# Pacing of the pool queue's indirect key/value row gathers in the attention layer's main path

A Trainium2 kernel in raw Bass, reviewed for correctness before it was run.

## The reference

~~~python
import numpy as np
import jax
import jax.numpy as jnp
def _softmax(x, axis=-1):
    return jax.nn.softmax(x, axis=axis)
def _gelu(x):
    return jax.nn.gelu(x, approximate=True)
def _silu(x):
    return jax.nn.silu(x)
def _sigmoid(x):
    return jax.nn.sigmoid(x)
def _layernorm(x, axis=-1, eps=1e-05):
    m = jnp.mean(x, axis=axis, keepdims=True)
    v = jnp.var(x, axis=axis, keepdims=True)
    return (x - m) / jnp.sqrt(v + eps)
def _scatter_add(tgt, idx, src, axis=0):
    return tgt.at[idx].add(src)
def _segment_sum(src, seg, n):
    return jax.ops.segment_sum(src, seg, n)
kernel_name = 'mk_gnn_resnorm_d4_gnn_r32_14f152'
def setup_inputs(seed: int=0):
    np.random.seed(seed)
    _w = jnp.asarray
    def _rec_inputs():
        import jax
        import jax.numpy as jnp
        _gk = jax.random.key(seed)
        x = -0.0001006 + 1 * jax.random.normal(jax.random.fold_in(_gk, 1), (3125, 96), jnp.float32)
        _s = jax.random.randint(jax.random.fold_in(_gk, 2), (50000,), 0, 3125, jnp.int32)
        _d = jax.random.randint(jax.random.fold_in(_gk, 3), (50000,), 0, 3125, jnp.int32)
        _loop = jnp.arange(3125, dtype=jnp.int32)
        src = jnp.concatenate([_s, _d, _loop])
        dst = jnp.concatenate([_d, _s, _loop])
        _o = jnp.argsort(dst, stable=True)
        src = src[_o]
        dst = dst[_o]
        edge_attr_96 = 5.93493e-05 + 1.00006 * jax.random.normal(jax.random.fold_in(_gk, 12), (103125, 96), jnp.float32)
        return (x, src, dst, edge_attr_96)
    x, src, dst, edge_attr_96 = _rec_inputs()
    def _L0_gnn_setup():
        import jax, jax.numpy as jnp
        import numpy as np
        N_NODES = 50000
        N_EDGES = 25000
        D = 96
        key = jax.random.key(seed)
        k_x, k_src, k_dst, k_ws, k_wn = jax.random.split(key, 5)
        x = jax.random.normal(k_x, (N_NODES, D), dtype=jnp.float32)
        src = jax.random.randint(k_src, (N_EDGES,), 0, N_NODES, dtype=jnp.int32)
        dst = jax.random.randint(k_dst, (N_EDGES,), 0, N_NODES, dtype=jnp.int32)
        W_self = jax.random.normal(k_ws, (D, D), dtype=jnp.float32) / np.sqrt(D)
        W_neigh = jax.random.normal(k_wn, (D, D), dtype=jnp.float32) / np.sqrt(D)
        b = jnp.zeros((D,), dtype=jnp.float32)
        return {'x': x, 'src': src, 'dst': dst, 'W_self': W_self, 'W_neigh': W_neigh, 'b': b}
    _L0_gnn_all = _L0_gnn_setup()
    _L0_gnn_in = {k: v for k, v in _L0_gnn_all.items() if k in ('W_self', 'W_neigh', 'b')}
    del _L0_gnn_all
    def _L1_gnn_setup():
        import jax, jax.numpy as jnp
        import numpy as np
        N_NODES = 50000
        N_EDGES = 25000
        IN_DIM = 96
        NUM_HEADS = 8
        HEAD_DIM = IN_DIM // NUM_HEADS
        key = jax.random.key(seed)
        ks = jax.random.split(key, 11)
        s = 1.0 / np.sqrt(IN_DIM)
        return {'x': jax.random.normal(ks[0], (N_NODES, IN_DIM), dtype=jnp.float32), 'edge_index': jax.random.randint(ks[1], (2, N_EDGES), 0, N_NODES, dtype=jnp.int64), 'edge_attr': jax.random.normal(ks[2], (N_EDGES, IN_DIM), dtype=jnp.float32), 'Wq': jax.random.normal(ks[3], (IN_DIM, IN_DIM), dtype=jnp.float32) * s, 'bq': jax.random.normal(ks[4], (IN_DIM,), dtype=jnp.float32) * s, 'Wk': jax.random.normal(ks[5], (IN_DIM, IN_DIM), dtype=jnp.float32) * s, 'bk': jax.random.normal(ks[6], (IN_DIM,), dtype=jnp.float32) * s, 'We': jax.random.normal(ks[7], (IN_DIM, IN_DIM), dtype=jnp.float32) * s, 'be': jax.random.normal(ks[8], (IN_DIM,), dtype=jnp.float32) * s, 'Wv': jax.random.normal(ks[9], (IN_DIM, IN_DIM), dtype=jnp.float32) * s, 'bv': jax.random.normal(ks[10], (IN_DIM,), dtype=jnp.float32) * s}
    _L1_gnn_all = _L1_gnn_setup()
    _L1_gnn_in = {k: v for k, v in _L1_gnn_all.items() if k in ('Wq', 'bq', 'Wk', 'bk', 'We', 'be', 'Wv', 'bv')}
    del _L1_gnn_all
    def _L2_gnn_setup():
        import jax, jax.numpy as jnp
        import numpy as np
        N_NODES = 50000
        N_EDGES = 25000
        IN_FEATS = 96
        OUT_FEATS = 96
        key = jax.random.key(seed)
        k1, k2, k3, k4, k5 = jax.random.split(key, 5)
        feat = jax.random.normal(k1, (N_NODES, IN_FEATS), dtype=jnp.float32)
        weight = jax.random.normal(k2, (IN_FEATS, OUT_FEATS), dtype=jnp.float32) * 0.05
        bias = jax.random.normal(k3, (OUT_FEATS,), dtype=jnp.float32) * 0.05
        src = jax.random.randint(k4, (N_EDGES,), 0, N_NODES, dtype=jnp.int64 if jax.config.jax_enable_x64 else jnp.int32)
        dst = jax.random.randint(k5, (N_EDGES,), 0, N_NODES, dtype=jnp.int64 if jax.config.jax_enable_x64 else jnp.int32)
        return {'feat': feat, 'weight': weight, 'bias': bias, 'src': src, 'dst': dst}
    _L2_gnn_all = _L2_gnn_setup()
    _L2_gnn_in = {k: v for k, v in _L2_gnn_all.items() if k in ('weight', 'bias')}
    del _L2_gnn_all
    def _L3_gnn_setup():
        import jax, jax.numpy as jnp
        import numpy as np
        N_NODES = 50000
        N_EDGES = 25000
        D_IN = 96
        D_OUT = 96
        key = jax.random.key(seed)
        k1, k2, k3, k4, k5, k6 = jax.random.split(key, 6)
        x = jax.random.normal(k1, (N_NODES, D_IN), dtype=jnp.float32)
        edge_index = jax.random.randint(k2, (2, N_EDGES), 0, N_NODES, dtype=jnp.int32)
        W_lin = jax.random.normal(k3, (D_OUT, D_IN), dtype=jnp.float32) * 0.1
        b_lin = jax.random.normal(k4, (D_OUT,), dtype=jnp.float32) * 0.1
        W_root = jax.random.normal(k5, (D_OUT, D_IN), dtype=jnp.float32) * 0.1
        b_root = jax.random.normal(k6, (D_OUT,), dtype=jnp.float32) * 0.1
        return {'x': x, 'edge_index': edge_index, 'W_lin': W_lin, 'b_lin': b_lin, 'W_root': W_root, 'b_root': b_root}
    _L3_gnn_all = _L3_gnn_setup()
    _L3_gnn_in = {k: v for k, v in _L3_gnn_all.items() if k in ('W_lin', 'b_lin', 'W_root', 'b_root')}
    del _L3_gnn_all
    return {'x': x, 'src': src, 'dst': dst, 'edge_attr_96': edge_attr_96, 'L0_gnn_W_self': _L0_gnn_in['W_self'], 'L0_gnn_W_neigh': _L0_gnn_in['W_neigh'], 'L0_gnn_b': _L0_gnn_in['b'], 'L1_gnn_Wq': _L1_gnn_in['Wq'], 'L1_gnn_bq': _L1_gnn_in['bq'], 'L1_gnn_Wk': _L1_gnn_in['Wk'], 'L1_gnn_bk': _L1_gnn_in['bk'], 'L1_gnn_We': _L1_gnn_in['We'], 'L1_gnn_be': _L1_gnn_in['be'], 'L1_gnn_Wv': _L1_gnn_in['Wv'], 'L1_gnn_bv': _L1_gnn_in['bv'], 'L2_gnn_weight': _L2_gnn_in['weight'], 'L2_gnn_bias': _L2_gnn_in['bias'], 'L3_gnn_W_lin': _L3_gnn_in['W_lin'], 'L3_gnn_b_lin': _L3_gnn_in['b_lin'], 'L3_gnn_W_root': _L3_gnn_in['W_root'], 'L3_gnn_b_root': _L3_gnn_in['b_root']}
def reference(x, src, dst, edge_attr_96, L0_gnn_W_self, L0_gnn_W_neigh, L0_gnn_b, L1_gnn_Wq, L1_gnn_bq, L1_gnn_Wk, L1_gnn_bk, L1_gnn_We, L1_gnn_be, L1_gnn_Wv, L1_gnn_bv, L2_gnn_weight, L2_gnn_bias, L3_gnn_W_lin, L3_gnn_b_lin, L3_gnn_W_root, L3_gnn_b_root):
    import jax
    import jax.numpy as jnp
    def _L0_gnn_ref(x, src, dst, W_self, W_neigh, b):
        import jax, jax.numpy as jnp
        import numpy as np
        N_NODES = 50000
        N_EDGES = 25000
        D = 96
        n = x.shape[0]
        msg = x[src]
        neigh_sum = jax.ops.segment_sum(msg, dst, num_segments=n)
        deg = jax.ops.segment_sum(jnp.ones(src.shape, x.dtype), dst, num_segments=n)
        h_neigh = neigh_sum / jnp.maximum(deg, 1.0)[:, None]
        return x @ W_self + h_neigh @ W_neigh + b
    def _L1_gnn_ref(x, edge_index, edge_attr, Wq, bq, Wk, bk, We, be, Wv, bv):
        import jax, jax.numpy as jnp
        import numpy as np
        N_NODES = 50000
        N_EDGES = 25000
        IN_DIM = 96
        NUM_HEADS = 8
        HEAD_DIM = IN_DIM // NUM_HEADS
        N = x.shape[0]
        H, D = (NUM_HEADS, HEAD_DIM)
        Q_h = (x @ Wq + bq).reshape(N, H, D)
        K_h = (x @ Wk + bk).reshape(N, H, D)
        V_h = (x @ Wv + bv).reshape(N, H, D)
        E = (edge_attr @ We + be).reshape(-1, H, D)
        src_idx = edge_index[0]
        dst_idx = edge_index[1]
        src = K_h[src_idx]
        dest = Q_h[dst_idx]
        score = src * dest / jnp.sqrt(jnp.asarray(D, x.dtype))
        score = score * E
        score = jnp.exp(jnp.clip(score.sum(-1, keepdims=True), -5.0, 5.0))
        msg = V_h[src_idx] * score
        wV = jax.ops.segment_sum(msg, dst_idx, num_segments=N)
        Z = jax.ops.segment_sum(score, dst_idx, num_segments=N)
        h_out = wV / (Z + 1e-06)
        return h_out.reshape(N, H * D)
    def _L2_gnn_ref(feat, weight, bias, src, dst):
        import jax, jax.numpy as jnp
        import numpy as np
        N_NODES = 50000
        N_EDGES = 25000
        IN_FEATS = 96
        OUT_FEATS = 96
        N = feat.shape[0]
        ones = jnp.ones(src.shape, dtype=feat.dtype)
        out_deg = jnp.clip(jax.ops.segment_sum(ones, src, num_segments=N), 1.0)
        in_deg = jnp.clip(jax.ops.segment_sum(ones, dst, num_segments=N), 1.0)
        feat_n = feat * (out_deg ** (-0.5))[:, None]
        agg = jax.ops.segment_sum(feat_n[src], dst, num_segments=N)
        rst = agg @ weight
        rst = rst * (in_deg ** (-0.5))[:, None]
        return rst + bias
    def _L3_gnn_ref(x, edge_index, W_lin, b_lin, W_root, b_root):
        import jax, jax.numpy as jnp
        import numpy as np
        N_NODES = 50000
        N_EDGES = 25000
        D_IN = 96
        D_OUT = 96
        src, dst = (edge_index[0], edge_index[1])
        n = x.shape[0]
        deg = jax.ops.segment_sum(jnp.ones(src.shape[0], dtype=x.dtype), dst, num_segments=n)
        dinv = jax.lax.rsqrt(jnp.maximum(deg, 1.0))
        norm = dinv[src] * dinv[dst]
        h = x @ W_lin.T + b_lin
        msgs = h[src] * norm[:, None]
        agg = jax.ops.segment_sum(msgs, dst, num_segments=n)
        out = agg + x @ W_root.T + b_root
        return jax.nn.relu(out)
    edge_index = jnp.stack([src, dst])
    x = _layernorm(x + _L0_gnn_ref(x, src, dst, L0_gnn_W_self, L0_gnn_W_neigh, L0_gnn_b), axis=-1)
    x = _layernorm(x + _L1_gnn_ref(x, edge_index, edge_attr_96, L1_gnn_Wq, L1_gnn_bq, L1_gnn_Wk, L1_gnn_bk, L1_gnn_We, L1_gnn_be, L1_gnn_Wv, L1_gnn_bv), axis=-1)
    x = _layernorm(x + _L2_gnn_ref(x, L2_gnn_weight, L2_gnn_bias, src, dst), axis=-1)
    x = _layernorm(x + _L3_gnn_ref(x, edge_index, L3_gnn_W_lin, L3_gnn_b_lin, L3_gnn_W_root, L3_gnn_b_root), axis=-1)
    return x
_drawn_inputs = setup_inputs
def setup_inputs(seed=0):
    import zlib
    import numpy as np
    out = dict(_drawn_inputs(seed))
    spreads = {'L0_gnn_b': (0.0, 0.1)}
    factors = {}
    for name, (base, spread) in spreads.items():
        noise = np.random.default_rng([zlib.crc32(name.encode()), seed]).standard_normal(out[name].shape)
        drawn = base * np.exp(spread * noise) if base else spread * noise
        out[name] = jnp.asarray(drawn.astype(out[name].dtype))
    for name, factor in factors.items():
        out[name] = (out[name] * factor).astype(out[name].dtype)
    return out
~~~

## The kernel before

This version passed the check below.

Parts that the change does not touch are left out, as marked.

~~~python
import concourse.bass as bass
from concourse import mybir
from contextlib import ExitStack
import math
def residual_gnn_kernel(nc, x_in, src_in, dst_in, ea_in, w_self, w_neigh, w_kvq, w_edge, w_gcn, w_lin_root, out, n_nodes, n_edges):
    fp32, bf16, i32 = mybir.dt.float32, mybir.dt.bfloat16, mybir.dt.int32
    fp16, u8 = mybir.dt.float16, mybir.dt.uint8
    ALU, ACT, AX = mybir.AluOpType, mybir.ActivationFunctionType, mybir.AxisListType.X
    P = 128
    D = 96
    H = 8
    HD = D // H
    NB = x_in.shape[0] // P
    NH = (n_nodes + P - 1) // P
    NR = NB * P
    NT = src_in.shape[1]
    G = 5
    CG = 6
    CT = G * CG
    C = NT // CT
    HT = CT // 2
    KV_RING = 6
    EA_RING = 3
    USED0 = KV_RING + 1
    LAG = 2
    QSCALE = float(HD) ** -0.5
    PAD_DST = 1 << 20
    LAST_BASE = NR - P
    PASSES_MAX = (n_nodes - 1) // P + 1
    SW = 20
    BT = 4
    BC = -(-NT // (2 * BT)) * 2
    NTP = BC * BT
    TILE_SLOTS = 12
    TILE_FIRST = (0, 1, 5, 8)
    KR = 3
    OUTSIDE = 8192.0
    NP = NB // 2
    KEYS = NH * SW
    TKEYS = NH * TILE_SLOTS
    ACT_H = 15
    KV_PIECES = 4
    BR = 3
    STEPS = 5
    SLICES = NH // STEPS
    PAIRS = NB // 2
    XQ = -(-NH // 4)
    RR = 3
    def slack(b):
        return min(-(-n_edges * (b + 1) // (n_nodes * BT)) + 2, BC)
    GROUPS = ((0, 5), (5, 10), (10, 15), (15, 19), (19, 22), (22, 24), (24, 25))
    CONV_AT = []
# ... lines 53 to 55 left out
    MM_AT = [t + 2 for t in CONV_AT]
    EV_AT = [MM_AT[STEPS * b + STEPS - 1] + 4 for b in range(NH)]
    LN_AT = [EV_AT[hi - 1] + 1 for lo, hi in GROUPS]
    SQRT_AT = [t + 1 for t in LN_AT]
    SCALE_AT = [t + 5 for t in SQRT_AT]
    NORM_AT = []
# ... lines 62 to 64 left out
    TR_AT = [t + 2 for t in NORM_AT]
    XT_AT = [t + 1 for t in TR_AT]
    KVQ_AT = [t + 2 for t in XT_AT]
    OUT_AT = [t + 1 for t in KVQ_AT]
    REST_AT = [t + 5 for t in OUT_AT]
    MIDQ_AT = [t + 1 for t in REST_AT]
    LOWQ_AT = [t + 5 for t in MIDQ_AT]
    SLOTS = LOWQ_AT[-1] + 1
    X_REST_AT, X_MID_AT, X_LOW_AT = 4, 6, 8
    OUT_CHUNKS, OUT_PIECES = 13, 6
    OUT_SLICE = -(-n_nodes // (OUT_CHUNKS * OUT_PIECES))
    PAIR_FROM = OUT_CHUNKS + 1
    LOOPED = 9
    LATE = {24: LOOPED, 26: LOOPED + 1}
    TAIL_B, TAIL_W = 2 * (LOOPED + len(LATE)), NH - 2 * (LOOPED + len(LATE))
    TAIL = LOOPED + len(LATE)
# ... lines 81 to 84 left out
    FIRST = 4
    ORDER = ([(b, part) for b in range(FIRST) for part in range(STEPS - 1)] + [(b, STEPS - 1) for b in range(FIRST)]
             + [(b, part) for b in range(FIRST, NH) for part in range(STEPS)])
    STEPS2 = NH * STEPS
    RS = 7
    LEAD = 4
    QW = 42
    NG = NT // G
    GROUP_FIRST = 256
    FULL_TILES = n_edges // P
    ROW_RING = 3
    GOOD_LAG = 3
    PLACE_STEPS = 8
    ROW_TURNS = -(-NT // P)
    ROW_WHOLE = NT // P
    TAIL_SUM, TAIL_INV, TAIL_NORM, TAIL_TURN, TAIL_XT, TAIL_MM, TAIL_HIGH, TAIL_LEFT, TAIL_MID, TAIL_LOW = (
# ... lines 101 to 130 left out
    with ctx:
        def sb(name, shape, dt=fp32):
            return ctx.enter_context(nc.sbuf_tensor(name, shape, dt))
        def pb(name, shape, dt=fp32):
            return ctx.enter_context(nc.psum_tensor(name, shape, dt))
        def sem(name):
            return ctx.enter_context(nc.semaphore(name))
        kv_tab = nc.dram_tensor("kv_tab", [NR, 2 * D], fp32, kind="Internal").ap()
        q_tab = nc.dram_tensor("q_tab", [NR, 3 * D], bf16, kind="Internal").ap()
        slot_row = nc.dram_tensor("slot_row", [1, NT * P], bf16, kind="Internal").ap()
        t2_tab = nc.dram_tensor("t2_tab", [NR, D], fp32, kind="Internal").ap()
        t3_tab = nc.dram_tensor("t3_tab", [NR, D], fp32, kind="Internal").ap()
        WA = D + 1
        WT = D + H
        sums = {0: nc.dram_tensor("sum0", [NR, WA], fp32, kind="Internal").ap(),
                1: nc.dram_tensor("sum1", [NR, WT], fp32, kind="Internal").ap(),
                2: nc.dram_tensor("sum2", [NR, WA], fp32, kind="Internal").ap(),
                3: nc.dram_tensor("sum3", [NR, WA], fp32, kind="Internal").ap()}
# ... lines 149 to 193 left out
        MID, LOW, HIGH, ONE = 0, D, 2 * D, 3 * D
# ... lines 195 to 198 left out
        def carve(n):
            nonlocal at
            at += n
            return area[:, at - n:at]
        kv = carve(KV_RING * G * 2 * D).rearrange("p (r g d) -> p r g d", r=KV_RING, g=G)
        rows_a = area[:, 0:KV_RING * G * WA].rearrange("p (r g d) -> p r g d", r=KV_RING, g=G)
        prod = carve(2 * G * D).rearrange("p (u n) -> p u n", u=2)
        ohT_more = carve(G * P // 2).bitcast(bf16).rearrange("p (g n) -> p g n", g=G)
# ... lines 207 to 218 left out
        RANGES = len(set(TILE_FIRST))
# ... lines 220 to 333 left out
        class Agg:
            def __init__(self, k):
                n = f"L{k}_"
                self.idx_ready = [sem(n + f"idx_ready{i}" + (f"_or_row_ready{i}" if k == 1 else "")) for i in range(2)]
                if k == 1:
                    self.gathered = [sem(n + f"gathered{i}") for i in range(KV_RING)]
                self.used = sem(n + "used")
                self.oh_ready = sem(n + "onehot")
# ... lines 342 to 347 left out
        A, B = Agg(1), Agg(0)
        L = {0: B, 1: A, 2: B, 3: B}
        TURN_OF = {0: 0, 2: 1, 3: 2}
        gathered_of = {0: [sem(f"L0_gathered{i}") for i in range(KV_RING)],
                       2: [f_lh, f_ll, f_lm, f_lo, f_lr, f_cd],
                       3: [p_rows, p_dev, p_ln, p_step, p_x2, p_tr]}
# ... lines 354 to 368 left out
        NL = 18
# ... lines 370 to 375 left out
        SPLIT = 4
# ... lines 377 to 381 left out
        TURN = {0: 1, 2: 2, 3: 3}
# ... lines 383 to 399 left out
        def _(sp):
# ... lines 401 to 422 left out
            def aggregate(k):
                a = L[k]
                with sp.Fori(0, npass) as turn:
                    p = pass_number(sp, k, turn, npass)
                    with sp.Fori(0, C) as c:
                        it = sp.snap(p * C + c)
                        for h in range(2):
                            sp.wait_ge(a.used, it * CG + (h * (CG // 2) + KV_RING - 2))
                            sp.dma_start(idx[:, h, :], src_in[:, bass.ds(c * CT + h * HT, HT)]).then_inc(a.idx_ready[h], 16)
            def attention():
                a = A
                def load_idx(it, c, h, first):
                    if not first:
                        sp.wait_ge(a.gathered[h * (CG // 2) + CG // 2 - 1], it * (16 * G))
                    sp.dma_start(idx[:, h, :], src_in[:, bass.ds(c * CT + h * HT, HT)]).then_inc(a.idx_ready[h], 16)
                def load_edges(it, c, g):
# ... lines 439 to 465 left out
                        if g == CG - 1 and not first:
                            store_rows(it, c - 1)
                            load_rows(it, c)
                stored_all(sp, s_q_stored)
                sp.wait_ge(a.go, 1)
                with sp.Fori(0, npass) as p:
                    wait_alone(sp, a.pass_ready, p + 1)
                    chunk(sp.snap(p * C), 0, first=True)
                    with sp.Fori(1, C) as c:
                        chunk(sp.snap(p * C + c), c)
                    store_rows(p * C + C, C - 1)
                sp.wait_ge(a.stored, npass * (16 * C))
            def load_sums(k, w):
                sp.wait_ge(sums_whole, TURN[k])
                sp.dma_start(agg[:, :, 0:w], rows(sums[k])).then_inc(sums_loaded, 16)
            def store_kv(a, b):
                sp.wait_ge(n_ea, b + 2)
                sp.dma_start(rows(kv_tab)[:, 2 * a:2 * b, :], kv_new[:, 2 * a:2 * b, :]).then_inc(s_kv_again, 16)
            def store_q(a, b, steps):
                sp.wait_ge(n_split, steps)
                sp.dma_start(rows(q_tab)[:, 2 * a:2 * b, :], parts[:, 2 * a:2 * b, 0:3 * D]).then_inc(s_q_again, 16)
            bad = load_bad(sp)
            with sp.If(bad):
                stored_all(sp, s_kv_stored)
                stored_all(sp, s_q_stored)
                sp.dma_start(xa[:, :, :], rows(x_in)).then_inc(sums_loaded, 16)
                aggregate(0)
                load_sums(0, WA)
                store_kv(0, 5)
                store_kv(5, 9)
                store_kv(9, 12)
                store_kv(12, NP)
                store_q(0, 8, 4 * SPLIT)
                store_q(8, NP, NP // 2 * SPLIT + 3)
                sp.wait_ge(s_q_again, 32)
                attention()
                for half in (slice(0, NP), slice(NP, NB)):
                    sp.dma_start(agg[:, half, 0:WT], rows(sums[1])[:, half, :]).then_inc(sums_half[half.start // NP], 16)
                sp.wait_ge(s_t2, 1)
                sp.dma_start(rows(t2_tab), ya[:, :, :]).then_inc(s_tab, 16)
                sp.wait_ge(s_tab, 16)
                sp.sem_inc(L[2].go, 1)
                aggregate(2)
                load_sums(2, WA)
                sp.wait_ge(s_t3, 1)
                sp.dma_start(rows(t3_tab), ya[:, :, :]).then_inc(s_tab, 16)
                sp.wait_ge(s_tab, 32)
                sp.sem_inc(L[3].go, 1)
                aggregate(3)
                load_sums(3, WA)
                sp.wait_ge(s_final, 1)
                full = n_nodes // P
                sp.dma_start(out[0:NL * P, :].rearrange("(b p) d -> p b d", p=P), xa[:, 0:NL, :]).then_inc(s_stored, 16)
                sp.wait_ge(s_norm, 4)
                sp.dma_start(out[NL * P:full * P, :].rearrange("(b p) d -> p b d", p=P), xa[:, NL:full, :]).then_inc(s_stored, 16)
                sp.dma_start(out[full * P:n_nodes, :], xa[0:n_nodes - full * P, full, :]).then_inc(s_stored, 16)
                sp.wait_ge(s_stored, 48)
            with sp.Else():
                sp.dma_start(dst_all[:, 0:NT], src_in).then_inc(s_idx, 16)
                sp.dma_start(first_f[0:1, 0:D], w_gcn[D:D + 1, :]).then_inc(s_bias_in, 16)
                a = A
                def base_of(c):
                    return sp.value_load(base_i[0:1, bass.ds(c + 1, 1)], min_val=0, max_val=LAST_BASE)
                def edges_in(c, g):
                    wait_alone(sp, a.e_done, c * CG + g + 1)
                    sp.dma_start(ea[0:D, g % EA_RING, :], ea_in[:, bass.ds(c * (CT * P) + g * (G * P), G * P)]
                                 ).then_inc(a.ea_ready[g % EA_RING], 16)
                def sums_out(c):
                    b = base_of(c)
                    sp.wait_ge(a.flush_ready, c + 1)
                    sp.dma_start(sums[1][bass.ds(b, P), :], flush[:, 0:WT]).then_inc(a.stored, 16)
                def sums_in(c, first=False):
                    b = base_of(c)
                    if not first:
                        sp.wait_ge(a.stored, c * 16)
                    sp.dma_start(flush[:, 0:WT], sums[1][bass.ds(b, P), :]).then_inc(a.rows_ready, 16)
                def pair_in(k):
                    sp.wait_ge(p_sum, k + 1)
                    sp.dma_start(pair_rows[:, 0:2, :], rows(sums[1])[:, bass.ds(k * 2, 2), :]).then_inc(p_rows, 16)
                def slots_in(c, g, first=False):
                    r = g % ROW_RING
                    b = sp.value_load(group_base[0:1, bass.ds(c * CG + g, 1)], min_val=0, max_val=n_nodes)
                    if not (first and g == 0):
                        wait_alone(sp, a.q_done, c * CG + g)
                    sp.dma_start(row_land[0:3 * QW, r, :],
                                 slot_row[0:1, bass.ds(c * (CT * P) + g * (G * P), G * P)].broadcast_to([3 * QW, G * P])
                                 ).then_inc(a.row_ready[r], 16)
                    for k in range(3):
                        sp.dma_start(q_ring[k * QW:(k + 1) * QW, r, :], q_tab[bass.ds(b, QW), k * D:(k + 1) * D]
                                     ).then_inc(a.query_ready[r], 16)
                def good_chunk(c, pair=None, first=False):
                    for g in range(CG):
                        slots_in(c, g, first)
                        edges_in(c, g)
                        if g == 0 and first:
                            sums_in(c, first)
                    if not first:
                        sums_out(c - 1)
                        sums_in(c)
                    if pair is not None:
                        pair_in(pair)
                sp.wait_ge(slots_cast, 1)
                sp.dma_start(slot_row[0:1, 0:ROW_WHOLE * P * P].rearrange("o (k p e) -> (o p) k e", p=P, e=P),
                             row_cast[:, 0:ROW_WHOLE, :]).then_inc(row_stored, 16)
                sp.dma_start(slot_row[0:1, ROW_WHOLE * P * P:NT * P].rearrange("o (p e) -> (o p) e", e=P),
                             row_cast[0:NT - ROW_WHOLE * P, ROW_WHOLE, :]).then_inc(row_stored, 16)
                stored_all(sp, s_q_stored)
                sp.wait_ge(a.go, 1)
                sp.wait_ge(a.pass_ready, 1)
                sp.wait_ge(g_step, PLACE_STEPS)
                sp.wait_ge(row_stored, 32)
                good_chunk(0, first=True)
                with sp.Fori(1, PAIR_FROM - 1) as c:
                    good_chunk(sp.snap(c + 0, min_val=1))
                with sp.Fori(0, LOOPED) as k:
                    good_chunk(sp.snap(k + (PAIR_FROM - 1)), pair=k)
                for c in range(PAIR_FROM - 1 + LOOPED, C):
                    good_chunk(c, pair=LATE.get(c + 1))
                sums_out(C - 1)
                sp.wait_ge(a.stored, C * 16)
                sp.wait_ge(p_sum, TAIL + 1)
                sp.dma_start(pair_rows[:, 0:TAIL_W, :], rows(sums[1])[:, TAIL_B:NH, :]).then_inc(p_rows, 16)
                for lo, hi in GROUPS2[2]:
                    sp.wait_ge(f_x1, 2 * NH + hi)
                    whole = min(hi, n_nodes // P)
                    if whole > lo:
                        sp.dma_start(out[lo * P:whole * P, :].rearrange("(b p) d -> p b d", p=P), xa[:, lo:whole, :]
                                     ).then_inc(s_stored, 16)
                    if whole < hi:
                        sp.dma_start(out[whole * P:n_nodes, :], xa[0:n_nodes - whole * P, whole, :]).then_inc(s_stored, 16)
                sp.wait_ge(s_stored, 16 * len(GROUPS2[2]))
        @block.gpsimd
        def _(pool):
            nc.gpsimd.memset(ident[:, :], 0.0).then_inc(s_pool, 1)
            nc.gpsimd.iota(iota_i[:, :], [[1, P]], base=0, channel_multiplier=0).then_inc(s_pool, 1)
            for t in range(RANGES):
                nc.gpsimd.iota(key_i[:, t, :].rearrange("p (h n) -> p h n", h=NH), [[SW, NH], [1, TILE_SLOTS]],
                               base=TILE_FIRST[t], channel_multiplier=0).then_inc(s_pool, 1)
            pool.wait_ge(s_pool, 1)
            nc.gpsimd.affine_select(out=ident[:, :], in_=ident[:, :], compare_op=ALU.not_equal, fill=1.0, base=0,
                                    pattern=[[-1, P]], channel_multiplier=1).then_inc(s_ident, 1)
            pool.wait_ge(s_ident, 1)
            nc.gpsimd.memset(xT[D:D + 1, :, :], 1.0).then_inc(s_xT_ones, 1)
            nc.gpsimd.memset(w_first[D:D + 1, 0:D], 0.0).then_inc(s_xT_ones, 1)
            npass = passes(pool)
            def add_window(a, k, w, b, n):
                pool.wait_ge(a.flush_ready, n + 1)
                pool.dma_start(sums[k][bass.ds(b, P), :], flush[:, 0:w], accum_op=ALU.add).then_inc(a.flushed, 16)
            def gathers(a, it, table, into, w_row, gathered):
                for g in range(CG):
                    h = g // (CG // 2)
                    if g % (CG // 2) == 0:
                        pool.wait_ge(a.idx_ready[h], (it + 1) * 16)
                    wait_alone(pool, a.used, it * CG + g + (USED0 + 1 - KV_RING))
                    for j in range(G):
                        col = (g % (CG // 2)) * G + j
                        pool.indirect_dma_start(
                            into[:, g % KV_RING, j, 0:w_row], None, table,
                            bass.IndirectOffsetOnAxis(ap=idx[:, h, col:col + 1], axis=0)
                            ).then_inc(gathered[g % KV_RING], 16)
            def run(k, table, w_row, w_sum):
                a = L[k]
                pool.wait_ge(a.go, 2 * TURN_OF[k] + 1)
                with pool.Fori(0, npass) as turn:
                    p = pass_number(pool, k, turn, npass)
                    wait_alone(pool, a.pass_ready, p + 1)
                    with pool.Fori(0, C) as c:
                        it = pool.snap(p * C + c)
                        gathers(a, it, table, rows_a, w_row, gathered_of[k])
                        b = pool.value_load(base_i[0:1, bass.ds(c, 1)], min_val=0, max_val=LAST_BASE)
                        add_window(a, k, w_sum, b, p * (C + 1) + c)
                    b = pool.value_load(base_i[0:1, C:C + 1], min_val=0, max_val=LAST_BASE)
                    add_window(a, k, w_sum, b, p * (C + 1) + C)
                pool.wait_ge(a.flushed, npass * ((TURN_OF[k] + 1) * 16 * (C + 1)))
                nc.gpsimd.sem_inc(sums_whole, 1)
            def attention():
                stored_all(pool, s_kv_stored)
                with pool.Fori(0, npass) as p:
                    with pool.Fori(0, C) as c:
                        gathers(A, pool.snap(p * C + c), kv_tab, kv, 2 * D, A.gathered)
            pool.wait_ge(s_zeroed, 96)
            bad = load_bad(pool)
            with pool.If(bad):
                run(0, x_in, D, WA)
                pool.wait_ge(s_kv_again, 16 * KV_PIECES)
                attention()
                run(2, t2_tab, D, WA)
                run(3, t3_tab, D, WA)
            with pool.Else():
                stored_all(pool, s_kv_stored)
                pool.wait_ge(s_idx, 16)
                for n in range(C * CG):
                    wait_alone(pool, A.used, n + (USED0 + 1 - KV_RING))
                    for j in range(G):
                        col = n * G + j
                        pool.indirect_dma_start(
                            kv[:, n % KV_RING, j, :], None, kv_tab,
                            bass.IndirectOffsetOnAxis(ap=dst_all[:, col:col + 1], axis=0)
                            ).then_inc(A.gathered[n % KV_RING], 16)
        @block.scalar
        def _(act):
            nc.scalar.preload_act_table(ACT.Sqrt)
            act.wait_ge(s_zeros, 1)
            nc.scalar.copy(counts[:, :, :].rearrange("p h n -> p (h n)").bitcast(fp32),
                           agg[:, 0, 0:1].broadcast_to([P, NH * NH * P // 4])).then_inc(b_clear, 1)
            def x_turned(q):
                w = min(4, NH - 4 * q) * P
                act.wait_ge(f_tr, q + 1)
                if q > 1:
                    act.wait_ge(f_kvq, 2 * q - 2)
                nc.scalar.copy(xT[0:D, q % 2, 0:w], turn_b[0:D, 0:w]).then_inc(f_xT, 1)
            def x_products(i):
                n = min(2, NH - 2 * i)
                act.wait_ge(f_kvq, i + 1)
                both = kvq_b[i % 2][:, 0:2 * n * D].rearrange("p (q d) -> p q d", q=n)
                nc.scalar.copy(xa[:, 2 * i:2 * i + n, :], both[:, :, 0:D])
                nc.scalar.copy(ya[:, 2 * i:2 * i + n, :], both[:, :, D:2 * D]).then_inc(f_kv, 1)
            for q in range(XQ):
                x_turned(q)
                for i in range(2 * q, min(2 * q + 2, PAIRS)):
                    x_products(i)
            act.wait_ge(f_kv, PAIRS)
            nc.scalar.copy(parts[:, 0:NH, HIGH:HIGH + D], xa[:, 0:NH, :]).then_inc(s_x_act, 1)
            act.wait_ge(b_clear, 1)
            def write_window(c, first):
                act.wait_ge(b_mm, c + 1)
                if c:
                    act.wait_ge(b_wr, c)
                if c >= CONV_AT[0]:
                    act.wait_ge(f_cv, sum(at <= c for at in CONV_AT))
                nc.scalar.copy(counts[:, :, bass.ds(first, SW)],
                               bank[c % BR][:, 0:KEYS].rearrange("p (h n) -> p h n", n=SW)).then_inc(b_wr, 1)
            def convert_slices(k, written):
                b, part = k // STEPS, k % STEPS
                act.wait_ge(b_wr, written)
                if k >= 4:
                    act.wait_ge(f_mm, k - 3)
                nc.scalar.copy(slices[:, k % 4, :, :], counts[:, part * SLICES:(part + 1) * SLICES, b * P:(b + 1) * P]
                               ).then_inc(f_cv, 1)
            def deviation(i):
                lo, hi = GROUPS[i]
                act.wait_ge(f_ln, i + 1)
                nc.scalar.activation(stat[:, 2, lo:hi], stat[:, 2, lo:hi], ACT.Sqrt).then_inc(f_sq, 1)
            def normalise_block(b):
                act.wait_ge(f_nr, [i for i, (lo, hi) in enumerate(GROUPS) if lo <= b < hi][0] + 1)
                nc.scalar.activation(xa[:, b, :], xa[:, b, :], ACT.Identity, bias=stat[:, 1, b:b + 1],
                                     scale=stat[:, 3, b:b + 1]).then_inc(f_x1, 1)
            def block_turned(b):
                act.wait_ge(f_tr, XQ + b + 1)
                if b >= 4:
                    act.wait_ge(f_kvq, PAIRS + b - 3)
                at = slice(b % 4 * P, (b % 4 + 1) * P)
                nc.scalar.copy(xT[0:D, 0, at], turn_b[0:D, at]).then_inc(f_xT, 1)
            def block_out(b):
                act.wait_ge(f_kvq, PAIRS + b + 1)
                if b >= RR:
                    act.wait_ge(s_kv_stored[b % RR], 16 * (b // RR))
                nc.scalar.copy(kv_row[:, b % RR, :], kvq_b[b % 2][:, 0:2 * D]).then_inc(f_kv, 1)
                if b >= RR:
                    act.wait_ge(s_q_stored[b % RR], 16 * (b // RR))
                nc.scalar.activation(q_row[:, b % RR, HIGH:HIGH + D], kvq_b[b % 2][:, 2 * D:3 * D], ACT.Copy,
                                     scale=QSCALE).then_inc(f_qh, 1)
            def q_mid(b):
                act.wait_ge(f_qr, b + 1)
                nc.scalar.copy(q_row[:, b % RR, MID:MID + D], q_left[:, b % 4, :]).then_inc(f_qm, 1)
            for t in range(SLOTS):
                for k in due(CONV_AT, t):
                    convert_slices(k, min(t, BC))
                if t < BC:
                    if t % 4 == 0:
                        firsts = load_firsts(act, t)
                    write_window(t, firsts[t % 4])
                if t == X_MID_AT:
                    act.wait_ge(s_x_dve, 1)
                    nc.scalar.copy(parts[:, 0:NH, MID:MID + D], xa[:, 0:NH, :]).then_inc(s_x_act, 1)
                for i in due(SQRT_AT, t):
                    deviation(i)
                for b in due(NORM_AT, t):
                    normalise_block(b)
                for b in due(XT_AT, t):
                    block_turned(b)
                for b in due(OUT_AT, t):
                    block_out(b)
                for b in due(MIDQ_AT, t):
                    q_mid(b)
            npass = passes(act)
            def node(m, ins, out2=None):
                def stage(i, u):
                    act.wait_ge(n_tr, i + (m * NP + 1))
                    for k, src in enumerate(ins):
                        if src is agg and m == 0:
                            for q in range(2):
                                last = nc.scalar.activation(xs[:, u, 2 * k + q, :],
                                                            agg[:, bass.ds(i * 2 + q, 1), 0:D].rearrange("p o d -> p (o d)"),
                                                            ACT.Copy, scale=stat[:, 0, bass.ds(i * 2 + q, 1)])
                        else:
                            last = nc.scalar.copy(xs[:, u, 2 * k:2 * k + 2, :], src[:, bass.ds(i * 2, 2), 0:D])
                    last.then_inc(n_staged, 1)
                def copy_transposes(i, u):
                    act.wait_ge(n_tr, i + (m * NP + 3))
                    act.wait_ge(n_mm, i + (m * NP + 1))
                    w = 2 * len(ins) * P
                    nc.scalar.copy(xT[0:D, u, 0:w], N_t[u][0:D, 0:w]).then_inc(n_xT, 1)
                def evict(i, u):
                    if out2 is not None:
                        act.wait_ge(n_mm, i + (m * NP + 3))
                        w = out2.shape[2]
                        nc.scalar.copy(out2[:, bass.ds(i * 2, 2), :],
                                       N_2[u][:, 0:2 * w].rearrange("p (q d) -> p q d", q=2)).then_inc(n_ea, 1)
                act.wait_ge(n_go, m + 1)
                stage(0, 0)
                stage(1, 1)
                copy_transposes(0, 0)
                with act.Fori(0, NP // 2 - 1) as i:
                    for u in range(2):
                        stage(i * 2 + (u + 2), u)
                        copy_transposes(i * 2 + (u + 1), 1 - u)
                        evict(i * 2 + u, u)
                stage(NP - 1, 0)
                for n in (NP - 3, NP - 2):
                    copy_transposes(n + 1, (n + 1) % 2)
                    evict(n, n % 2)
                evict(NP - 1, 0)
            roots = [0]
            def root_of(ap):
                roots[0] += 1
                act.wait_ge(s_sqrt_in, roots[0])
                nc.scalar.activation(ap, ap, ACT.Sqrt).then_inc(s_sqrt, 1)
            norms = [0]
            def normalise():
                root_of(stat[:, 2, :])
                norms[0] += 1
                act.wait_ge(s_norm_in, norms[0])
                for b in range(NL, NB):
                    last = nc.scalar.activation(xa[:, b, :], ya[:, b, :], ACT.Identity, bias=stat[:, 1, b:b + 1],
                                                scale=stat[:, 3, b:b + 1])
                last.then_inc(s_norm, 1)
            a = A
            def transposed(it, g):
                n = it * CG + g
                act.wait_ge(a.ohT_ps, n + 3)
                act.wait_ge(a.q_done, n + 1)
                nc.scalar.copy(ohT[:, g % 2, :, :].rearrange("p g n -> p (g n)"),
                               T_ps[g % 2][:, 0:G * P]).then_inc(a.ohT_sb, 1)
            def query_window(it):
                act.wait_ge(a.q_ready, (it + 1) * 16)
                act.wait_ge(a.q_done, it * CG + 2)
                nc.scalar.copy(q_win[:, :], q_land[:, :]).then_inc(a.qwin, 1)
            def weights(it, g):
                n = it * CG + g
                act.wait_ge(a.sc, n + 1)
                act.wait_ge(a.seg, n + 1)
                nc.scalar.activation(msg[:, g % 2, :, D:WT], sc[:, g % 2, :].rearrange("p (g h) -> p g h", h=H),
                                     ACT.Exp).then_inc(a.exp, 1)
            def widened(it, g):
                act.wait_ge(a.seg, it * CG + g + 1)
                nc.scalar.copy(oh[:, g % 2, :, :].rearrange("p g n -> p (g n)"),
                               oh_b[:, g % 2, :, :].rearrange("p g n -> p (g n)")).then_inc(a.oh32, 1)
            def chunk(it, first=False):
                for g in range(CG):
                    transposed(it, g)
                    if g == 0:
                        query_window(it)
                    if g >= LAG:
                        weights(it, g - LAG)
                    elif not first:
                        weights(act.snap(it - 1, min_val=0), g - LAG + CG)
                    widened(it, g)
            def edge_ones():
                nc.scalar.copy(ea[D:D + 1, :, :].rearrange("p r n -> p (r n)"),
                               ones[D:D + 1, 0:1].broadcast_to([1, EA_RING * G * P])).then_inc(A.go, 1)
            bad = load_bad(act)
            with act.If(bad):
                node(0, [xa, agg])
                normalise()
                node(1, [xa], kv_new)
                root_of(dinv_in[:, :])
                act.wait_ge(n_go, 2)
                edge_ones()
                with act.Fori(0, npass) as p:
                    chunk(act.snap(p * C), first=True)
                    with act.Fori(1, C) as c:
                        chunk(act.snap(p * C + c))
                    for g in range(CG - LAG, CG):
                        weights(p * C + (C - 1), g)
                root_of(dinv_out[:, :])
                normalise()
                node(2, [agg])
                normalise()
                node(3, [xa], r3)
                normalise()
# ... lines 857 to 988 left out
        def _(pe):
# ... lines 990 to 1086 left out
            def aggregate(k):
                a = L[k]
                with pe.Fori(0, npass) as turn:
                    p = pass_number(pe, k, turn, npass)
                    with pe.Fori(0, C) as c:
                        it, own = pe.snap(p * C + c), pe.snap(turn * C + c)
                        pe.wait_ge(a.flush_ready, p * (C + 1) + c + 1)
                        for g in range(CG):
                            r = g % KV_RING
                            pe.wait_ge(gathered_of[k][r], (own + 1) * (16 * G))
                            pe.wait_ge(a.oh_ready, it * CG + g + 1)
# ... lines 1098 to 1314 left out
        def _(dve):
# ... lines 1316 to 1322 left out
            V = nc.vector
# ... lines 1324 to 1427 left out
            WRONG = float(1 << 24)
# ... lines 1429 to 1541 left out
            def aggregate(k):
# ... lines 1543 to 1546 left out
                with dve.Fori(0, npass) as turn:
                    p = pass_number(dve, k, turn, npass)
                    open_pass(k, p)
                    with dve.Fori(0, C) as c:
                        it = dve.snap(p * C + c)
                        for g in range(CG):
                            dve.wait_ge(a.used, it * CG + g + KV_RING)
                            onehot(oh[:, g % 2, :, :], P, slot, c * CT + g * G).then_inc(a.oh_ready, 1)
                        dve.wait_ge(a.used, (it + 1) * CG + USED0)
# ... lines 1556 to 1653 left out
            Q_STEPS = NP // 2 * SPLIT + 3
            a = A
            def scores(it, g):
                u, r, n = g % 2, g % KV_RING, it * CG + g
                dve.wait_ge(a.e_done, n + EA_RING + 1)
                dve.wait_ge(a.gathered[r], (it + 1) * (16 * G))
                pr = prod[:, u, :].rearrange("p (g d) -> p g d", g=G)
                V.tensor_tensor(pr, kv[:, r, :, 0:D], E_ps[u][:, 0:G * D].rearrange("p (g d) -> p g d", g=G),
# ... lines 1662 to 1672 left out
            def messages(it, g):
                u, r, n = g % 2, g % KV_RING, it * CG + g
                dve.wait_ge(a.exp, n + 1)
                w = msg[:, u, :, D:WT].unsqueeze(3).broadcast_to([P, G, H, HD])
# ... lines 1677 to 1684 left out
            PIECES = 3
            SLICE = -(-n_nodes // (C * PIECES))
# ... lines 1687 to 1805 left out
            with dve.Else():
# ... lines 1807 to 1824 left out
                PAIR_STEPS = 15
# ... lines 1826 to 1895 left out
                def good_scores(c, g):
                    r, n = g % KV_RING, c * CG + g
                    dve.wait_ge(a.e_done, n + EA_RING + 1)
                    dve.wait_ge(a.gathered[r], (c + 1) * (16 * G))
                    V.tensor_tensor(prod[:, g % 2, :].rearrange("p (g d) -> p g d", g=G), kv[:, r, :, 0:D],
                                    E_3[g % 3][:, 0:G * D].rearrange("p (g d) -> p g d", g=G), ALU.mult).then_inc(a.t1, 1)
                def good_messages(c, g):
                    u, r, n = g % 2, g % KV_RING, c * CG + g
                    dve.wait_ge(a.exp, n + 1)
                    w = whole_2[u][:, :, D:WT].unsqueeze(3).broadcast_to([P, G, H, HD])
# ... lines 1906 to 2048 left out
def kernel(x, src, dst, edge_attr_96, L0_gnn_W_self, L0_gnn_W_neigh, L0_gnn_b, L1_gnn_Wq, L1_gnn_bq, L1_gnn_Wk, L1_gnn_bk,
# ... lines 2050 to 2055 left out
    P, NR, NT, E, N = 128, 26 * 128, 810, 103125, 3125
    A = np.asarray
# ... lines 2058 to 2082 left out
    args = [nc.dram_tensor(n, list(a.shape), mb.dt.from_np(a.dtype), kind="ExternalInput").ap() for n, a in arrays.items()]
    out = nc.dram_tensor("out", [N, 96], mb.dt.float32, kind="ExternalOutput").ap()
# ... lines 2085 to 2088 left out
~~~

## The change

In the normal path the pool engine fetches key/value rows with one indirect DMA per 128-edge column: 810 columns, in groups of five, into a six-slot ring. The change bounds how many of these gathers are outstanding. Before issuing column `col`, the pool waits for column `col - 2` on the `A.gathered` semaphore that column increments, so at most two gathers are in flight. The gathered data, the ring layout and the consumers' waits stay as they were.

~~~diff
--- before.py
+++ after.py
@@ -657,8 +657,11 @@
                 for n in range(C * CG):
                     wait_alone(pool, A.used, n + (USED0 + 1 - KV_RING))
                     for j in range(G):
                         col = n * G + j
+                        if col >= 2:
+                            ahead, which = (col - 2) // G, (col - 2) % G
+                            wait_alone(pool, A.gathered[ahead % KV_RING], ahead // KV_RING * (16 * G) + (which + 1) * 16)
                         pool.indirect_dma_start(
                             kv[:, n % KV_RING, j, :], None, kv_tab,
                             bass.IndirectOffsetOnAxis(ap=dst_all[:, col:col + 1], axis=0)
                             ).then_inc(A.gathered[n % KV_RING], 16)
~~~

## The check

The check is the build for the chip, then a run in the instruction-level simulator with its race detector on. The run must end, and the outputs must be finite and agree with the reference within bounds. The ways it can end:

A. it passes
B. a data race: two accesses to the same memory (SBUF, PSUM or DRAM) that nothing orders, a PSUM bank conflict among them
C. a semaphore race: a wait that different increments can meet, or an increment or clear that is not ordered with a wait and can change what the wait sees
D. deadlock or hang: instructions wait on each other for ever, whether the build finds the cycle, the simulator stops, or the run times out
E. NaN or inf turns up in an output or on the way
F. wrong values: finite, but they differ from the reference by more than the check allows
G. a read of memory that was never written or still holds another tile's data, or an access out of bounds
H. the build refuses the kernel: no space, an operand or instruction that the hardware rules do not allow, or a check of the builder such as low-precision accumulation
I. the chip stops the program with an error

## The review, before the run

**What changes.** Only the pool's `Else` branch changes. Each gather with `col >= 2` is now preceded by `wait_alone(pool, A.gathered[ahead % KV_RING], ahead // KV_RING * (16 * G) + (which + 1) * 16)`. No operand, shape, address or dtype changes, so a new fault must come from semaphores, ordering or liveness.

**Counts.** NT = 810, G = 5, CG = 6 and C = 27, so there are 162 groups. Group n increments `A.gathered[n % 6]` by 5 × 16 = 80. The groups before `ahead` on that semaphore number `ahead // 6`, so the base is `ahead // 6 * 80`. Column `which` brings the nominal total to base + 16·(which + 1). The arithmetic is right if the gathers complete one after another.

**Liveness.** Every target is at most the sum of increments already issued by the pool itself. For col = 2 the target is 16 and 32 have been issued. For col = 7 the target is 80 on slot 0, and all 80 have been issued. The DMAs depend on no later pool instruction, so there is no cycle. The older wait on `A.used` still precedes the first column of each group. Holding the pool back cannot starve DVE, because each full group still reaches its multiple of 80.

**Which increments can meet the new wait.** This is the doubtful place. At col = 2, columns 0 and 1 have both been issued. Both carry `.then_inc(A.gathered[n % KV_RING], 16)` with n = 0, and nothing orders their completions. The wait is for 16 on that semaphore while up to 32 can arrive. It can be met by column 0, by column 1, or by part of each.

The pattern within a group n is as follows:

| j | waits for | other gather in flight on that semaphore |
|---|---|---|
| 0 | group n−1, 64 | group n−1, which = 4 |
| 1 | group n−1, 80 | none; column j = 0 uses the next slot |
| 2 | group n, 16 | j = 1 |
| 3 | group n, 32 | j = 2 |
| 4 | group n, 48 | j = 3 |

Targets are relative to the slot's base. Only the j = 1 wait names a full total. The other four in five are intermediate counts with a second DMA outstanding on the same semaphore.

The Trainium skill's page "DMA: Bandwidth & Descriptors" describes this case. Each of the 16 engines posts its own +1, so with two DMAs in flight on one semaphore a count for the first can be filled by the second. It also says that sharing a queue does not order completions. The pool queue therefore gives no excuse.

**The code elsewhere.** In the code shown, DMA waits either name the complete sum or have one DMA in flight per semaphore:
- DVE waits `a.gathered[r], (c + 1) * (16 * G)`, the whole group.
- `row_stored` is waited at 32 after two stores.
- `s_kv_stored[b % RR]` is split per ring slot.
- `sums_in` waits on `a.stored` before the next `sums_out` is issued.

The new wait breaks that discipline.

**Data effects.** No consumer relies on the new wait. `kv` reads are still guarded by the full 80, and slot reuse is still guarded by `A.used`. `dst_all` is guarded by `s_idx` at 16 and `kv_tab` by `stored_all(pool, s_kv_stored)`. An early release would only let more than two gathers into flight, so values stay right and no memory race is added. A checker that looks only at bytes would accept this, but one that checks the meaning of waits would not.

**Other checks.** `A.gathered` is a dedicated set of semaphores and is not shared with `gathered_of[2]` or `gathered_of[3]`, so its base is zero on entry. The `bad` branch is a separate path. The expressions are Python integers. `wait_alone` is already used by this engine. Numerics are untouched.

**Least trust:** the intermediate `A.gathered` waits for j = 0, 2, 3 and 4, first reached at col = 2. The way out for this version is a checker that treats pool-queue DMAs as completing in order.

Chances: A 0.25, B 0.02, C 0.67, D 0.03, E 0.005, F 0.01, G 0.005, H 0.01, I 0.00.

Forecast: C.

## The result

The version failed with a semaphore race.

~~~text
SemaphoreRace: Pool (I-3314) waits for semaphore $175 L1_gathered0 >= 16, which can be met by Pool (I-3309) (incremented it to 16) and also by Pool (I-3312) (incremented it to 32): on hardware the wait may pass after either.
~~~

## The repair

A later version passed the same check. Against the failing version:

~~~diff
--- before.py
+++ after.py
@@ -651,22 +651,21 @@
                 attention()
                 run(2, t2_tab, D, WA)
                 run(3, t3_tab, D, WA)
             with pool.Else():
                 stored_all(pool, s_kv_stored)
                 pool.wait_ge(s_idx, 16)
                 for n in range(C * CG):
                     wait_alone(pool, A.used, n + (USED0 + 1 - KV_RING))
                     for j in range(G):
+                        if j == 1 and n >= 1:
+                            wait_alone(pool, A.gathered[(n - 1) % KV_RING], ((n - 1) // KV_RING + 1) * (16 * G))
                         col = n * G + j
-                        if col >= 2:
-                            ahead, which = (col - 2) // G, (col - 2) % G
-                            wait_alone(pool, A.gathered[ahead % KV_RING], ahead // KV_RING * (16 * G) + (which + 1) * 16)
                         pool.indirect_dma_start(
                             kv[:, n % KV_RING, j, :], None, kv_tab,
                             bass.IndirectOffsetOnAxis(ap=dst_all[:, col:col + 1], axis=0)
                             ).then_inc(A.gathered[n % KV_RING], 16)
         @block.scalar
         def _(act):
             nc.scalar.preload_act_table(ACT.Sqrt)
             act.wait_ge(s_zeros, 1)
             nc.scalar.copy(counts[:, :, :].rearrange("p h n -> p (h n)").bitcast(fp32),
~~~

## Why

**The fault.** Except at j = 1, each wait made by the three added lines is for an intermediate count of a semaphore while a second, unordered DMA on the same semaphore may be in flight:

`wait_alone(pool, A.gathered[ahead % KV_RING], ahead // KV_RING * (16 * G) + (which + 1) * 16)`

All five gathers of a group end with `.then_inc(A.gathered[n % KV_RING], 16)`. The target assumes that a total of (which + 1) × 16 above the base means columns 0 to `which` of that group have landed. The semaphore only counts increments. It does not record which gather they came from.

**How the message comes about.** The target on ring slot 0 is ahead // 6 × 80 + (which + 1) × 16. It equals 16 only for ahead = 0 and which = 0, so the reported wait is the one before column 2.

1. Column 0 (n = 0, j = 0) is issued with no new wait. It raises slot 0 to 16, so it is I-3309.
2. Column 1 (n = 0, j = 1) is issued with no new wait. It raises slot 0 to 32, so it is I-3312.
3. The pool reaches column 2 and waits for 16, which is I-3314. Nothing orders the completions of the two gathers, so either can satisfy the wait.

The same arithmetic covers most of the later waits. There are 808 new waits in all, for columns 2 to 809. At j = 0 the target is 64 of group n−1 while its fifth gather may be in flight. At j = 2, 3 and 4 the targets are 16, 32 and 48 of group n, each with the next gather already issued. Only j = 1 with n ≥ 1 asks for the full 80 of group n−1. That gives 161 unambiguous waits and 647 ambiguous ones. The tool printed only the first; the rest is counted from the code.

**The repair.** The removed lines `if col >= 2:`, `ahead, which = ...` and their `wait_alone` carried all the ambiguous waits. The new lines keep one wait per group:

`if j == 1 and n >= 1:` with target `((n - 1) // KV_RING + 1) * (16 * G)`

At j = 1, col − 2 = 5(n−1) + 4. The failing formula there gave ahead = n−1, which = 4 and (n−1) // 6 × 80 + 80. The repair therefore keeps exactly the safe waits of the failing version and drops the others.

The kept wait has a single meaning. All five gathers of group n−1 are issued by then. The next group on that ring slot is n+5, which is not issued yet. So 80 above the base is reached only when every one of the five has completed.

This cures the fault; it does not merely silence the check. The price is a looser limit. Between two waits, the five gathers of group n and the first of group n+1 can be outstanding, six in all instead of the intended two. Moving `col = n * G + j` below the wait has nothing to do with the fault.

**Not settled.** No run shows whether the gathers can finish out of order on silicon. No run shows whether the other 646 waits would each be reported, or whether pacing of either kind helps speed. Two in flight could also be kept with a separate semaphore for each in-flight gather, with the consumers' waits on `A.gathered` changed to match (not run).

## On a chip

The ambiguity is real on a chip: the Trainium skill's page "DMA: Bandwidth & Descriptors" says the 16 engines finish independently and that two DMAs in flight on one semaphore can satisfy a wait meant for the first. In the code shown, that wait only paces issue, while reads of `kv` wait for the whole group and slot reuse waits on `A.used`. The likely harm is therefore only a weaker limit than two gathers in flight, not wrong values; no hardware run is shown.

## The review in hindsight

The review was right in letter and in place. The deciding step was to list, for each j, which other gather was still in flight on the semaphore being waited on, rather than only checking that the targets added up. It first confirmed that the arithmetic was right "if the gathers complete one after another", then asked what ordered them and found nothing.

It named column 2 with 16 expected and up to 32 possible, which are the figures in the tool's message. Its table also singled out j = 1 as the only wait on a full total, and that is the wait the repair keeps. The remaining doubt, whether the checker treats pool-queue DMAs as completing in order, could not be closed from the code shown. The tool's message closes it. The review has a slip, which does not touch the outcome: under Liveness it gives the target of 80 on slot 0 to column 7. That target belongs to column 6; column 7 waits for 16 on slot 1, where 32 have been issued.

## What to carry to other kernels

When a change adds a wait on a DMA semaphore, list every DMA that may already be issued on that semaphore when the wait is reached. For each one that the target does not count, check what holds it back until those that are counted have completed. Sharing an issuing queue does not order completions. To limit the number in flight, consider waiting on a full group total before any later transfer on that semaphore is issued, or giving each in-flight transfer its own semaphore.
